# A change to a kernel

A Trainium2 kernel in Tile for eight cores. Each change is traced through the code before it is run; then its result is given, and at the end why.

## The inputs

From the reference program:

~~~python
kernel_name = 'mk_adj_seq_d1_adj_r2_a7f8b7'
~~~

The reference program's inputs, by name, type and shape, before any split over the cores:

~~~text
x: bfloat16 [8, 1024, 256]
adj: bfloat16 [8, 1024, 1024]
L0_gnn_Wq: bfloat16 [256, 256]
L0_gnn_bq: bfloat16 [256]
L0_gnn_Wk: bfloat16 [256, 256]
L0_gnn_bk: bfloat16 [256]
L0_gnn_Wv: bfloat16 [256, 256]
L0_gnn_bv: bfloat16 [256]
L0_gnn_Wo: bfloat16 [256, 256]
L0_gnn_bo: bfloat16 [256]
L0_gnn_gamma: bfloat16 [256]
L0_gnn_beta: bfloat16 [256]
~~~

## The kernel

This version passes the check below.

~~~python
import math
import concourse.bass as bass
from concourse import mybir
from concourse.libnrt import PhysicalAddress, get_dma_mask_from_physical
from concourse.masks import make_identity
BF = mybir.dt.bfloat16
F32 = mybir.dt.float32
AF = mybir.ActivationFunctionType
OP = mybir.AluOpType
N, D, H, DK = 1024, 256, 8, 32
NT = N // 128
NCH = 4
QT_PER = NT // NCH
SCALE = 1.0 / math.sqrt(DK)
def input_shard_spec():
    b = ("core_a", "core_b", "hbm")
    return {"x": (b, None, None), "adj": (b, None, None)}
def kernel(tc, ins, outs):
    nc = tc.nc
    x, adj, out = ins["x"][:, :, :], ins["adj"][:, :, :], outs[0][:, :, :]
    W = {k: ins["L0_gnn_W" + k][:, :] for k in "qkvo"}
    B = {k: ins["L0_gnn_b" + k][:] for k in "qkvo"}
    with (
        tc.tile_pool(name="const", bufs=1) as cp,
        tc.tile_pool(name="work", bufs=3) as wp,
        tc.tile_pool(name="small", bufs=4) as sp,
        tc.tile_pool(name="ps_s", bufs=2, space=bass.MemoryType.PSUM) as ps_s,
        tc.tile_pool(name="ps_o", bufs=2, space=bass.MemoryType.PSUM) as ps_o,
        tc.tile_pool(name="ps_m", bufs=2, space=bass.MemoryType.PSUM) as ps_m,
    ):
        xs = cp.tile([128, NT, D], BF, name="xs")
        xr = x[0].rearrange("(p t) d -> p t d", t=NT)
        nc.sync.dma_start(xs[:, 0:4, :], xr[:, 0:4, :])
        nc.scalar.dma_start(xs[:, 4:8, :], xr[:, 4:8, :])
        wn = {}
        for k, eng in zip("qkvo", (nc.sync, nc.scalar, nc.sync, nc.scalar)):
            wn[k] = cp.tile([128, 2, D], BF, name=f"wn_{k}")
            eng.dma_start(wn[k][:], W[k].rearrange("(a p) d -> p a d", p=128))
        bqk = cp.tile([128, 2, 2], BF, name="bqk")
        nc.gpsimd.dma_start(bqk[:, 0, :], B["q"].rearrange("(g p) -> p g", p=128))
        nc.gpsimd.dma_start(bqk[:, 1, :], B["k"].rearrange("(g p) -> p g", p=128))
        brow = cp.tile([1, 2, D], BF, name="brow")
        nc.gpsimd.dma_start(brow[:, 0, :], B["v"].unsqueeze(0))
        nc.gpsimd.dma_start(brow[:, 1, :], B["o"].unsqueeze(0))
        gb = cp.tile([128, 2, D], BF, name="gb")
        nc.gpsimd.dma_start(gb[:, 0, :], ins["L0_gnn_gamma"][:].unsqueeze(0).to_broadcast([128, D]))
        nc.gpsimd.dma_start(gb[:, 1, :], ins["L0_gnn_beta"][:].unsqueeze(0).to_broadcast([128, D]))
        ar = adj[0].rearrange("(p t) k -> p t k", t=NT)
        adjn = []
        for c in range(NCH):
            a = cp.tile([128, QT_PER, N], BF, name=f"adjn{c}")
            adjn.append(a)
            for t in range(QT_PER):
                (nc.sync if t == 0 else nc.scalar).dma_start(a[:, t, :], ar[:, c * QT_PER + t, :])
        ident = cp.tile([128, 128], BF, name="ident")
        make_identity(nc, ident[:])
        ones = cp.tile([1, 128], BF, name="ones")
        nc.vector.memset(ones[:], 1.0)
        mhalf = cp.tile([128, QT_PER], F32, name="mhalf")
        nc.vector.memset(mhalf[:], -0.5)
        v_sb = cp.tile([128, NT, H, DK + 1], BF, name="v_sb")
        nc.gpsimd.memset(v_sb[:], 1.0)
        wT = {}
        for k in "qkvo":
            wT[k] = cp.tile([128, 2, D], BF, name=f"wT_{k}")
        def weight_transpose(k):
            pt = ps_m.tile([128, 2, D], BF, name="m_ps", tag="m")
            for a in range(2):
                for b in range(2):
                    nc.tensor.transpose(
                        pt[:, a, b * 128 : (b + 1) * 128], wn[k][:, b, a * 128 : (a + 1) * 128], ident[:]
                    )
            nc.vector.tensor_copy(wT[k][:], pt[:])
        xT = cp.tile([128, 2, N], BF, name="xT")
        for half in range(2):
            pt = ps_m.tile([128, 2, 512], BF, name="m_ps", tag="m")
            for a in range(2):
                for i in range(4):
                    nc.tensor.transpose(
                        pt[:, a, i * 128 : (i + 1) * 128],
                        xs[:, half * 4 + i, a * 128 : (a + 1) * 128],
                        ident[:],
                    )
            nc.vector.tensor_copy(xT[:, :, half * 512 : (half + 1) * 512], pt[:])
        for k in "qk":
            weight_transpose(k)
        qkT = [cp.tile([128, 2, N], BF, name=f"qkT{i}") for i in range(2)]
        for g in range(2):
            for i, k in enumerate("qk"):
                pp = ps_s.tile([128, 2, 512], F32, name="s_ps", tag="s")
                for half in range(2):
                    for a in range(2):
                        nc.tensor.matmul(
                            pp[:, half, :],
                            wT[k][:, a, g * 128 : (g + 1) * 128],
                            xT[:, a, half * 512 : (half + 1) * 512],
                            start=(a == 0),
                            stop=(a == 1),
                        )
                dst = qkT[i][:, g, :].rearrange("p (h f) -> p h f", h=2)
                if i == 0:
                    nc.vector.tensor_scalar(dst, pp[:], bqk[:, i, g : g + 1], None, op0=OP.add)
                else:
                    nc.vector.tensor_scalar(dst, pp[:], bqk[:, i, g : g + 1], None, op0=OP.add)
        weight_transpose("v")
        for tp in range(4):
            pv = ps_o.tile([128, 2, D], F32, name="o_ps", tag="o")
            for j in range(2):
                t = tp * 2 + j
                for a in range(2):
                    nc.tensor.matmul(
                        pv[:, j, :], xT[:, a, t * 128 : (t + 1) * 128], wT["v"][:, a, :], start=(a == 0), stop=False
                    )
                nc.tensor.matmul(pv[:, j, :], ones[:], brow[:, 0, :], start=False, stop=True)
            nc.scalar.copy(
                v_sb[:, tp * 2 : tp * 2 + 2, :, 0:DK], pv[:].rearrange("p t (h d) -> p t h d", h=H)
            )
        weight_transpose("o")
        adjT = [cp.tile([128, NT, QT_PER, 128], BF, name=f"adjT{c}") for c in range(NCH)]
        def adj_part(c, hf):
            pt = ps_m.tile([128, 4, QT_PER, 128], BF, name="m_ps", tag="m")
            src = adjn[c][:].rearrange("p t (k j) -> p t j k", j=NT)
            for j in range(4):
                for t in range(QT_PER):
                    nc.tensor.transpose(pt[:, j, t, :], src[:, t, hf * 4 + j, :], ident[:])
            nc.vector.tensor_scalar(adjT[c][:, hf * 4 : hf * 4 + 4, :, :], pt[:], 1e-8, None, op0=OP.max)
        onat = [cp.tile([128, QT_PER, D], BF, name=f"onat{c}") for c in range(NCH)]
        ysb = [cp.tile([128, QT_PER, D], BF, name=f"ysb{c}") for c in range(NCH)]
        recv = [cp.tile([128, 8, QT_PER * D], BF, name=f"recv{c}") for c in range(NCH)]
        outv = out.rearrange("r (p t) d -> p r t d", t=NT)
        def tail(c):
            oT = sp.tile([128, 2, QT_PER, 128], BF, name="oT")
            pt = ps_m.tile([128, 2, QT_PER, 128], BF, name="m_ps", tag="m")
            for t in range(QT_PER):
                for a in range(2):
                    nc.tensor.transpose(pt[:, a, t, :], onat[c][:, t, a * 128 : (a + 1) * 128], ident[:])
            nc.vector.tensor_copy(oT[:], pt[:])
            py = ps_m.tile([128, QT_PER, D], F32, name="m_ps", tag="m")
            for t in range(QT_PER):
                nc.tensor.matmul(py[:, t, :], ident[:], xs[:, c * QT_PER + t, :], start=True, stop=False)
                nc.tensor.matmul(py[:, t, :], ones[:], brow[:, 1, :], start=False, stop=False)
                for a in range(2):
                    nc.tensor.matmul(py[:, t, :], oT[:, a, t, :], wT["o"][:, a, :], start=False, stop=(a == 1))
            st = sp.tile([128, QT_PER, 6], F32, name="st")
            mv = sp.tile([128, QT_PER, 2], F32, name="mv")
            rs = sp.tile([128, QT_PER], F32, name="rs")
            for t in range(QT_PER):
                nc.vector.bn_stats(st[:, t, :], py[:, t, :])
                nc.vector.bn_aggr(mv[:, t, :], st[:, t, :])
            nc.gpsimd.tensor_scalar(rs[:], mv[:, :, 1], 1e-5, None, op0=OP.add)
            nc.gpsimd.tensor_tensor(rs[:], rs[:], mhalf[:], op=OP.pow)
            z = sp.tile([128, QT_PER, D], BF, name="z")
            for t in range(QT_PER):
                nc.vector.tensor_scalar(
                    z[:, t, :], py[:, t, :], mv[:, t, 0:1], rs[:, t : t + 1], op0=OP.subtract, op1=OP.mult
                )
            nc.vector.tensor_tensor(z[:], z[:], gb[:, 0:1, :].to_broadcast([128, QT_PER, D]), op=OP.mult)
            nc.vector.tensor_tensor(ysb[c][:], z[:], gb[:, 1:2, :].to_broadcast([128, QT_PER, D]), op=OP.add)
        with tc.collective(
            replica_groups=[list(range(8))], shared_outs=[r[:] for r in recv], sems=NCH
        ) as cc:
            def exchange(c):
                for arm in tc.SwitchCoreId([mybir.EngineType.Pool, mybir.EngineType.SP], n=128):
                    me = arm.logical % 8
                    zero = next(
                        PhysicalAddress.from_phys(k)
                        for k in range(int(arm) // 8 * 8, int(arm) // 8 * 8 + 8)
                        if LOGICAL[k] % 8 == 0
                    )
                    if me:
                        cc.remote_dma(
                            recv[c][:, me, :],
                            ysb[c][:].rearrange("p t d -> p (t d)"),
                            remote_sem=cc.sems[c],
                            pid=zero.pnc,
                            routing_id=zero.rid,
                            dma_engine_mask=get_dma_mask_from_physical(arm.pa.phys, zero.phys),
                        )
                    else:
                        base = int(arm) // 8 * 8
                        total = sum(
                            bin(get_dma_mask_from_physical(k, zero.phys)).count("1")
                            for k in range(base, base + 8)
                            if k != zero.phys
                        )
                        if c == 0:
                            cc.wait_entry_barrier(synchronizes=[recv[0][:]])
                        cc.wait_inc(cc.sems[c], total, acquire=[recv[c][:]])
                        nc.sync.dma_start(
                            outv[:, 0, c * QT_PER : (c + 1) * QT_PER, :], ysb[c][:]
                        )
                        nc.sync.dma_start(
                            outv[:, 1:8, c * QT_PER : (c + 1) * QT_PER, :],
                            recv[c][:, 1:8, :].rearrange("p r (t d) -> p r t d", t=QT_PER),
                        )
            units = [(c, g, pr, kp) for c in range(NCH) for g in range(2) for pr in range(2) for kp in range(4)]
            sps, pms, ops = {}, {}, {}
            def score(i):
                c, g, pr, kp = units[i]
                s = ps_s.tile([128, 2, 2, 256], F32, name="s_ps", tag="s")
                for k2 in range(2):
                    for h in range(2):
                        r = (pr * 2 + h) * DK
                        kt = kp * 2 + k2
                        nc.tensor.matmul(
                            s[:, h, k2, :],
                            qkT[1][r : r + DK, g, kt * 128 : (kt + 1) * 128],
                            qkT[0][r : r + DK, g, c * 256 : (c + 1) * 256],
                            start=True,
                            stop=True,
                        )
                sps[i] = s
            def soft(i):
                c, g, pr, kp = units[i]
                pe = wp.tile([128, 2, 512], BF, name="pe")
                nc.scalar.activation(pe[:], sps.pop(i)[:].rearrange("p h k q -> p h (k q)"), AF.Exp, scale=SCALE)
                pm = wp.tile([128, 2, 2, QT_PER, 128], BF, name="pm")
                nc.vector.tensor_tensor(
                    pm[:].rearrange("p h k t q -> p h (k t q)"),
                    pe[:],
                    adjT[c][:, kp * 2 : kp * 2 + 2, :, :]
                    .rearrange("p k t q -> p (k t q)")
                    .unsqueeze(1)
                    .to_broadcast([128, 2, 512]),
                    op=OP.mult,
                )
                pms[i] = pm
            def pv(i):
                c, g, pr, kp = units[i]
                if pr == 0 and kp == 0:
                    ops[c, g] = ps_o.tile([128, QT_PER, 4, DK + 1], F32, name="o_ps", tag="o")
                o, pm = ops[c, g], pms.pop(i)
                for k2 in range(2):
                    for h in range(2):
                        for t in range(QT_PER):
                            first = pr == 0 and kp == 0 and k2 == 0 and h == 0 and t == 0
                            last = pr == 1 and kp == 3 and k2 == 1 and h == 1 and t == QT_PER - 1
                            nc.tensor.matmul(
                                o[:, t, pr * 2 + h, :],
                                pm[:, h, k2, t, :],
                                v_sb[:, kp * 2 + k2, g * 4 + pr * 2 + h, :],
                                start=first,
                                stop=last,
                                skip_group_check=True,
                            )
                if pr == 1 and kp == 3:
                    rc = sp.tile([128, QT_PER, 4, 1], F32, name="rc")
                    nc.vector.reciprocal(rc[:], o[:, :, :, DK : DK + 1])
                    nc.vector.tensor_tensor(
                        onat[c][:, :, g * 128 : (g + 1) * 128].rearrange("p t (h d) -> p t h d", h=4),
                        o[:, :, :, 0:DK],
                        rc[:].to_broadcast([128, QT_PER, 4, DK]),
                        op=OP.mult,
                    )
            adj_part(0, 0)
            adj_part(0, 1)
            score(0)
            score(1)
            n = len(units)
            for i in range(n):
                c, r = divmod(i, 16)
                soft(i)
                if i + 2 < n:
                    score(i + 2)
                if i >= 1:
                    pv(i - 1)
                if c + 1 < NCH and r in (8, 12):
                    adj_part(c + 1, (r - 8) // 4)
                if c and r == 3:
                    tail(c - 1)
                if c and r == 7:
                    exchange(c - 1)
            pv(n - 1)
            tail(NCH - 1)
            exchange(NCH - 1)
def _logical():
    from concourse.libnrt import ArmIdentity
    return [ArmIdentity(k, n=128).logical for k in range(128)]
LOGICAL = _logical()
~~~

## The check

Each version is built for the chip and then run in the instruction-level simulator with its race detector on. The run must end, and the outputs must be finite and agree with the reference within bounds. A version can fail by a data race, a semaphore race, a deadlock, NaN or inf, wrong values, a read of memory that it has not written, or a refusal by the build. The simulator fills memory that was never written with NaN and refuses most reads of bytes that still belong to an earlier tile. Tile gives a tile its slot at its first write; tiles of one tag take their slots in the order in which the code first writes them, while other ready work may be reordered; a deadlock over slots is found when the kernel is built. The race detector takes semaphore waits and drains, with what follows from them, as order. Queue order serves between TensorE's matmuls and transposes, except in the row-tile case below; on another engine it does not order a compute instruction's write after an earlier compute instruction's read, whatever the distance. It also counts as data races, when nothing orders them, two engines on one PSUM bank and 32-partition quadrant, reads included; two matmuls from different row tiles of one tiling mode into one bank and quadrant; and two Pool instructions in which different Q7 cores both read or both write the same 16 partitions, the cores being counted from each operand's start partition. A wait on an engine's compute instruction covers its earlier compute instructions. Most reads of SBUF or PSUM bytes last written under another tensor's name are refused, padding included.

## Change 1, to the kernel above

~~~diff
--- before.py
+++ after.py
@@ -1,7 +1,7 @@
 import math
 import concourse.bass as bass
 from concourse import mybir
-from concourse.libnrt import PhysicalAddress, get_dma_mask_from_physical
+from concourse.libnrt import ArmIdentity, PhysicalAddress, get_dma_mask_from_physical
 from concourse.masks import make_identity
 BF = mybir.dt.bfloat16
 F32 = mybir.dt.float32
@@ -9,9 +9,9 @@
 OP = mybir.AluOpType
 N, D, H, DK = 1024, 256, 8, 32
 NT = N // 128
-NCH = 4
-QT_PER = NT // NCH
+CH = [(0, 2), (2, 2), (4, 2), (6, 1), (7, 1)]
 SCALE = 1.0 / math.sqrt(DK)
+LOGICAL = [ArmIdentity(k, n=128).logical for k in range(128)]
 def input_shard_spec():
     b = ("core_a", "core_b", "hbm")
     return {"x": (b, None, None), "adj": (b, None, None)}
@@ -22,151 +22,183 @@
     B = {k: ins["L0_gnn_b" + k][:] for k in "qkvo"}
     with (
         tc.tile_pool(name="const", bufs=1) as cp,
-        tc.tile_pool(name="work", bufs=3) as wp,
-        tc.tile_pool(name="small", bufs=4) as sp,
-        tc.tile_pool(name="ps_s", bufs=2, space=bass.MemoryType.PSUM) as ps_s,
-        tc.tile_pool(name="ps_o", bufs=2, space=bass.MemoryType.PSUM) as ps_o,
-        tc.tile_pool(name="ps_m", bufs=2, space=bass.MemoryType.PSUM) as ps_m,
+        tc.tile_pool(name="work", bufs=4) as wp,
+        tc.tile_pool(name="small", bufs=3) as sp,
+        tc.tile_pool(name="ps_s", bufs=3, space=bass.MemoryType.PSUM) as ps_s,
+        tc.tile_pool(name="ps_o", bufs=1, space=bass.MemoryType.PSUM) as ps_o,
+        tc.tile_pool(name="ps_m", bufs=1, space=bass.MemoryType.PSUM) as ps_m,
     ):
-        xs = cp.tile([128, NT, D], BF, name="xs")
+        ident = cp.tile([128, 128], BF, name="ident")
+        make_identity(nc, ident[:])
         xr = x[0].rearrange("(p t) d -> p t d", t=NT)
-        nc.sync.dma_start(xs[:, 0:4, :], xr[:, 0:4, :])
-        nc.scalar.dma_start(xs[:, 4:8, :], xr[:, 4:8, :])
-        wn = {}
-        for k, eng in zip("qkvo", (nc.sync, nc.scalar, nc.sync, nc.scalar)):
-            wn[k] = cp.tile([128, 2, D], BF, name=f"wn_{k}")
+        ar = adj[0].rearrange("(p t) k -> p t k", t=NT)
+        xs = [cp.tile([128, 2, D], BF, name=f"xs{i}") for i in range(4)]
+        wn = {k: cp.tile([128, 2, D], BF, name=f"wn_{k}") for k in "qkvo"}
+        adjn = [cp.tile([128, nt, N], BF, name=f"adjn{c}") for c, (_, nt) in enumerate(CH)]
+        b8 = cp.tile([6, 128], BF, name="b8")
+        bo = cp.tile([1, D], BF, name="bo")
+        gb = cp.tile([128, 2, D], BF, name="gb")
+        def load_x(eng, i):
+            eng.dma_start(xs[i][:], xr[:, 2 * i : 2 * i + 2, :])
+        def load_w(eng, k):
             eng.dma_start(wn[k][:], W[k].rearrange("(a p) d -> p a d", p=128))
-        bqk = cp.tile([128, 2, 2], BF, name="bqk")
-        nc.gpsimd.dma_start(bqk[:, 0, :], B["q"].rearrange("(g p) -> p g", p=128))
-        nc.gpsimd.dma_start(bqk[:, 1, :], B["k"].rearrange("(g p) -> p g", p=128))
-        brow = cp.tile([1, 2, D], BF, name="brow")
-        nc.gpsimd.dma_start(brow[:, 0, :], B["v"].unsqueeze(0))
-        nc.gpsimd.dma_start(brow[:, 1, :], B["o"].unsqueeze(0))
-        gb = cp.tile([128, 2, D], BF, name="gb")
+        def load_adj(eng, c):
+            t0, nt = CH[c]
+            eng.dma_start(adjn[c][:], ar[:, t0 : t0 + nt, :])
+        load_x(nc.sync, 0)
+        load_w(nc.scalar, "k")
+        load_w(nc.sync, "q")
+        nc.scalar.dma_start(b8[0:2, :], B["q"].rearrange("(g p) -> g p", p=128))
+        nc.scalar.dma_start(b8[2:4, :], B["k"].rearrange("(g p) -> g p", p=128))
+        load_x(nc.sync, 1)
+        load_adj(nc.sync, 0)
+        load_w(nc.scalar, "v")
+        load_x(nc.sync, 2)
+        load_x(nc.sync, 3)
+        load_adj(nc.sync, 1)
+        nc.gpsimd.dma_start(b8[4:6, :], B["v"].rearrange("(g p) -> g p", p=128))
+        load_w(nc.sync, "o")
+        nc.gpsimd.dma_start(bo[:], B["o"].unsqueeze(0))
         nc.gpsimd.dma_start(gb[:, 0, :], ins["L0_gnn_gamma"][:].unsqueeze(0).to_broadcast([128, D]))
         nc.gpsimd.dma_start(gb[:, 1, :], ins["L0_gnn_beta"][:].unsqueeze(0).to_broadcast([128, D]))
-        ar = adj[0].rearrange("(p t) k -> p t k", t=NT)
-        adjn = []
-        for c in range(NCH):
-            a = cp.tile([128, QT_PER, N], BF, name=f"adjn{c}")
-            adjn.append(a)
-            for t in range(QT_PER):
-                (nc.sync if t == 0 else nc.scalar).dma_start(a[:, t, :], ar[:, c * QT_PER + t, :])
-        ident = cp.tile([128, 128], BF, name="ident")
-        make_identity(nc, ident[:])
-        ones = cp.tile([1, 128], BF, name="ones")
-        nc.vector.memset(ones[:], 1.0)
-        mhalf = cp.tile([128, QT_PER], F32, name="mhalf")
+        for c in range(2, len(CH)):
+            load_adj(nc.sync, c)
+        one = cp.tile([128, 128], BF, name="one")
+        nc.vector.memset(one[:], 1.0)
+        mone = cp.tile([128, 256], F32, name="mone")
+        nc.vector.memset(mone[:], -1.0)
+        mhalf = cp.tile([128, 2], F32, name="mhalf")
         nc.vector.memset(mhalf[:], -0.5)
-        v_sb = cp.tile([128, NT, H, DK + 1], BF, name="v_sb")
-        nc.gpsimd.memset(v_sb[:], 1.0)
-        wT = {}
-        for k in "qkvo":
-            wT[k] = cp.tile([128, 2, D], BF, name=f"wT_{k}")
-        def weight_transpose(k):
-            pt = ps_m.tile([128, 2, D], BF, name="m_ps", tag="m")
+        warm = sp.tile([128, 1], F32, name="warm")
+        nc.scalar.activation(warm[:], mhalf[:, 0:1], AF.Exp)
+        wT = {k: cp.tile([128, 2, D], BF, name=f"wT_{k}") for k in "qkvo"}
+        xT = [cp.tile([128, 2, 256], BF, name=f"xT{i}") for i in range(4)]
+        qT = [cp.tile([128, 2, nt * 128], BF, name=f"qT{c}") for c, (_, nt) in enumerate(CH)]
+        kT = [cp.tile([128, 2, 256], BF, name=f"kT{i}") for i in range(4)]
+        v_sb = [cp.tile([128, 2, D], BF, name=f"v{i}") for i in range(4)]
+        adjT = [cp.tile([128, NT, nt, 128], BF, name=f"adjT{c}") for c, (_, nt) in enumerate(CH)]
+        bT = cp.tile([128, 6], F32, name="bT")
+        bvT = cp.tile([128, 2], BF, name="bvT")
+        brow = cp.tile([1, D], BF, name="brow")
+        def ps(pool, shape, dt):
+            return (
+                ps_s.tile(shape, dt, name="s_ps", tag="s") if pool == "s" else ps_m.tile(shape, dt, name="m_ps", tag="m")
+            )
+        def evict(eng, dst, src, bias=None):
+            if eng is nc.scalar:
+                if bias is None:
+                    nc.scalar.copy(dst, src)
+                else:
+                    nc.scalar.activation(dst, src, AF.Identity, bias=bias)
+            elif bias is None:
+                nc.vector.tensor_copy(dst, src)
+            else:
+                nc.vector.tensor_scalar(dst, src, bias, None, op0=OP.add)
+        def w_part(k, gs, pool, eng):
+            pt = ps(pool, [128, 2, D], BF)
             for a in range(2):
-                for b in range(2):
+                for g in gs:
                     nc.tensor.transpose(
-                        pt[:, a, b * 128 : (b + 1) * 128], wn[k][:, b, a * 128 : (a + 1) * 128], ident[:]
-                    )
-            nc.vector.tensor_copy(wT[k][:], pt[:])
-        xT = cp.tile([128, 2, N], BF, name="xT")
-        for half in range(2):
-            pt = ps_m.tile([128, 2, 512], BF, name="m_ps", tag="m")
+                        pt[:, a, g * 128 : (g + 1) * 128], wn[k][:, g, a * 128 : (a + 1) * 128], ident[:]
+                    )
+            sl = slice(gs[0] * 128, (gs[-1] + 1) * 128)
+            evict(eng, wT[k][:, :, sl], pt[:, :, sl])
+        def x_part(i, pool, eng):
+            pt = ps(pool, [128, 2, 256], BF)
             for a in range(2):
-                for i in range(4):
+                for j in range(2):
                     nc.tensor.transpose(
-                        pt[:, a, i * 128 : (i + 1) * 128],
-                        xs[:, half * 4 + i, a * 128 : (a + 1) * 128],
-                        ident[:],
-                    )
-            nc.vector.tensor_copy(xT[:, :, half * 512 : (half + 1) * 512], pt[:])
-        for k in "qk":
-            weight_transpose(k)
-        qkT = [cp.tile([128, 2, N], BF, name=f"qkT{i}") for i in range(2)]
-        for g in range(2):
-            for i, k in enumerate("qk"):
-                pp = ps_s.tile([128, 2, 512], F32, name="s_ps", tag="s")
-                for half in range(2):
-                    for a in range(2):
-                        nc.tensor.matmul(
-                            pp[:, half, :],
-                            wT[k][:, a, g * 128 : (g + 1) * 128],
-                            xT[:, a, half * 512 : (half + 1) * 512],
-                            start=(a == 0),
-                            stop=(a == 1),
-                        )
-                dst = qkT[i][:, g, :].rearrange("p (h f) -> p h f", h=2)
-                if i == 0:
-                    nc.vector.tensor_scalar(dst, pp[:], bqk[:, i, g : g + 1], None, op0=OP.add)
-                else:
-                    nc.vector.tensor_scalar(dst, pp[:], bqk[:, i, g : g + 1], None, op0=OP.add)
-        weight_transpose("v")
-        for tp in range(4):
-            pv = ps_o.tile([128, 2, D], F32, name="o_ps", tag="o")
+                        pt[:, a, j * 128 : (j + 1) * 128], xs[i][:, j, a * 128 : (a + 1) * 128], ident[:]
+                    )
+            evict(eng, xT[i][:], pt[:])
+        def bias_part(pool):
+            pt = ps(pool, [128, 6], BF)
+            nc.tensor.transpose(pt[:, 0:4], b8[0:4, :], ident[0:4, 0:4])
+            nc.vector.tensor_copy(bT[:, 0:4], pt[:, 0:4])
+        def proj(dst, k, g, i, sl, pool, eng):
+            n = sl.stop - sl.start
+            pp = ps(pool, [128, n], F32)
+            for a in range(2):
+                nc.tensor.matmul(
+                    pp[:], wT[k][:, a, g * 128 : (g + 1) * 128], xT[i][:, a, sl], start=(a == 0), stop=(a == 1)
+                )
+            col = (0 if k == "q" else 2) + g
+            evict(eng, dst, pp[:], bias=bT[:, col : col + 1])
+        def k_part(i, g, pool, eng):
+            proj(kT[i][:, g, :], "k", g, i, slice(0, 256), pool, eng)
+        def q_part(c, g, pool, eng):
+            t0, nt = CH[c]
+            o = (t0 % 2) * 128
+            proj(qT[c][:, g, :], "q", g, t0 // 2, slice(o, o + nt * 128), pool, eng)
+        def v_part(i, pool, eng):
+            pv_ = ps(pool, [128, 2, D], F32)
             for j in range(2):
-                t = tp * 2 + j
                 for a in range(2):
                     nc.tensor.matmul(
-                        pv[:, j, :], xT[:, a, t * 128 : (t + 1) * 128], wT["v"][:, a, :], start=(a == 0), stop=False
-                    )
-                nc.tensor.matmul(pv[:, j, :], ones[:], brow[:, 0, :], start=False, stop=True)
-            nc.scalar.copy(
-                v_sb[:, tp * 2 : tp * 2 + 2, :, 0:DK], pv[:].rearrange("p t (h d) -> p t h d", h=H)
-            )
-        weight_transpose("o")
-        adjT = [cp.tile([128, NT, QT_PER, 128], BF, name=f"adjT{c}") for c in range(NCH)]
-        def adj_part(c, hf):
-            pt = ps_m.tile([128, 4, QT_PER, 128], BF, name="m_ps", tag="m")
+                        pv_[:, j, :], xT[i][:, a, j * 128 : (j + 1) * 128], wT["v"][:, a, :],
+                        start=(a == 0), stop=(a == 1),
+                    )
+            evict(eng, v_sb[i][:], pv_[:])
+        def brow_part(pool):
+            pt = ps(pool, [128, 6], BF)
+            nc.tensor.transpose(pt[:, 0:6], b8[:], ident[0:6, 0:6])
+            nc.vector.tensor_copy(bvT[:], pt[:, 4:6])
+            pb = ps(pool, [1, D], F32)
+            for a in range(2):
+                nc.tensor.matmul(pb[:], bvT[:, a : a + 1], wT["o"][:, a, :], start=(a == 0), stop=False)
+            nc.tensor.matmul(pb[:], one[0:1, 0:1], bo[:], start=False, stop=True)
+            nc.vector.tensor_copy(brow[:], pb[:])
+        def adj_part(c, hf, pool):
+            nt = CH[c][1]
+            nj = 8 // nt
+            pt = ps(pool, [128, nj, nt, 128], BF)
             src = adjn[c][:].rearrange("p t (k j) -> p t j k", j=NT)
-            for j in range(4):
-                for t in range(QT_PER):
-                    nc.tensor.transpose(pt[:, j, t, :], src[:, t, hf * 4 + j, :], ident[:])
-            nc.vector.tensor_scalar(adjT[c][:, hf * 4 : hf * 4 + 4, :, :], pt[:], 1e-8, None, op0=OP.max)
-        onat = [cp.tile([128, QT_PER, D], BF, name=f"onat{c}") for c in range(NCH)]
-        ysb = [cp.tile([128, QT_PER, D], BF, name=f"ysb{c}") for c in range(NCH)]
-        recv = [cp.tile([128, 8, QT_PER * D], BF, name=f"recv{c}") for c in range(NCH)]
+            for j in range(nj):
+                for t in range(nt):
+                    nc.tensor.transpose(pt[:, j, t, :], src[:, t, hf * nj + j, :], ident[:])
+            nc.vector.tensor_scalar(adjT[c][:, hf * nj : hf * nj + nj, :, :], pt[:], 1e-8, None, op0=OP.max)
+        oT = [cp.tile([128, 2, nt * 128], BF, name=f"oT{c}") for c, (_, nt) in enumerate(CH)]
+        ysb = [cp.tile([128, nt, D], BF, name=f"ysb{c}") for c, (_, nt) in enumerate(CH)]
+        recv = [cp.tile([128, 8, nt * D], BF, name=f"recv{c}") for c, (_, nt) in enumerate(CH)]
         outv = out.rearrange("r (p t) d -> p r t d", t=NT)
         def tail(c):
-            oT = sp.tile([128, 2, QT_PER, 128], BF, name="oT")
-            pt = ps_m.tile([128, 2, QT_PER, 128], BF, name="m_ps", tag="m")
-            for t in range(QT_PER):
-                for a in range(2):
-                    nc.tensor.transpose(pt[:, a, t, :], onat[c][:, t, a * 128 : (a + 1) * 128], ident[:])
-            nc.vector.tensor_copy(oT[:], pt[:])
-            py = ps_m.tile([128, QT_PER, D], F32, name="m_ps", tag="m")
-            for t in range(QT_PER):
-                nc.tensor.matmul(py[:, t, :], ident[:], xs[:, c * QT_PER + t, :], start=True, stop=False)
-                nc.tensor.matmul(py[:, t, :], ones[:], brow[:, 1, :], start=False, stop=False)
-                for a in range(2):
-                    nc.tensor.matmul(py[:, t, :], oT[:, a, t, :], wT["o"][:, a, :], start=False, stop=(a == 1))
-            st = sp.tile([128, QT_PER, 6], F32, name="st")
-            mv = sp.tile([128, QT_PER, 2], F32, name="mv")
-            rs = sp.tile([128, QT_PER], F32, name="rs")
-            for t in range(QT_PER):
+            t0, nt = CH[c]
+            last = c == len(CH) - 1
+            py = ps("m", [128, nt, D], F32)
+            for t in range(nt):
+                tt = t0 + t
+                nc.tensor.matmul(py[:, t, :], ident[:], xs[tt // 2][:, tt % 2, :], start=True, stop=False)
+                nc.tensor.matmul(py[:, t, :], one[0:1, :], brow[:], start=False, stop=False)
+                for g in range(2):
+                    nc.tensor.matmul(
+                        py[:, t, :], oT[c][:, g, t * 128 : (t + 1) * 128], wT["o"][:, g, :],
+                        start=False, stop=(g == 1),
+                    )
+            st = sp.tile([128, nt, 6], F32, name="st")
+            mv = sp.tile([128, nt, 2], F32, name="mv")
+            rs = sp.tile([128, nt], F32, name="rs")
+            for t in range(nt):
                 nc.vector.bn_stats(st[:, t, :], py[:, t, :])
                 nc.vector.bn_aggr(mv[:, t, :], st[:, t, :])
-            nc.gpsimd.tensor_scalar(rs[:], mv[:, :, 1], 1e-5, None, op0=OP.add)
-            nc.gpsimd.tensor_tensor(rs[:], rs[:], mhalf[:], op=OP.pow)
-            z = sp.tile([128, QT_PER, D], BF, name="z")
-            for t in range(QT_PER):
+            nc.vector.tensor_scalar(rs[:], mv[:, :, 1], 1e-5, None, op0=OP.add)
+            nc.gpsimd.tensor_tensor(rs[:], rs[:], mhalf[:, 0:nt], op=OP.pow)
+            z = sp.tile([128, nt, D], BF, name="z")
+            for t in range(nt):
                 nc.vector.tensor_scalar(
                     z[:, t, :], py[:, t, :], mv[:, t, 0:1], rs[:, t : t + 1], op0=OP.subtract, op1=OP.mult
                 )
-            nc.vector.tensor_tensor(z[:], z[:], gb[:, 0:1, :].to_broadcast([128, QT_PER, D]), op=OP.mult)
-            nc.vector.tensor_tensor(ysb[c][:], z[:], gb[:, 1:2, :].to_broadcast([128, QT_PER, D]), op=OP.add)
+            eng = nc.vector if last else nc.gpsimd
+            eng.tensor_tensor(z[:], z[:], gb[:, 0:1, :].to_broadcast([128, nt, D]), op=OP.mult)
+            eng.tensor_tensor(ysb[c][:], z[:], gb[:, 1:2, :].to_broadcast([128, nt, D]), op=OP.add)
         with tc.collective(
-            replica_groups=[list(range(8))], shared_outs=[r[:] for r in recv], sems=NCH
+            replica_groups=[list(range(8))], shared_outs=[r[:] for r in recv], sems=len(CH)
         ) as cc:
             def exchange(c):
+                t0, nt = CH[c]
                 for arm in tc.SwitchCoreId([mybir.EngineType.Pool, mybir.EngineType.SP], n=128):
                     me = arm.logical % 8
-                    zero = next(
-                        PhysicalAddress.from_phys(k)
-                        for k in range(int(arm) // 8 * 8, int(arm) // 8 * 8 + 8)
-                        if LOGICAL[k] % 8 == 0
-                    )
+                    base = int(arm) // 8 * 8
+                    zero = next(PhysicalAddress.from_phys(k) for k in range(base, base + 8) if LOGICAL[k] % 8 == 0)
                     if me:
                         cc.remote_dma(
                             recv[c][:, me, :],
@@ -177,7 +209,6 @@
                             dma_engine_mask=get_dma_mask_from_physical(arm.pa.phys, zero.phys),
                         )
                     else:
-                        base = int(arm) // 8 * 8
                         total = sum(
                             bin(get_dma_mask_from_physical(k, zero.phys)).count("1")
                             for k in range(base, base + 8)
@@ -186,94 +217,136 @@
                         if c == 0:
                             cc.wait_entry_barrier(synchronizes=[recv[0][:]])
                         cc.wait_inc(cc.sems[c], total, acquire=[recv[c][:]])
+                        nc.sync.dma_start(outv[:, 0, t0 : t0 + nt, :], ysb[c][:])
                         nc.sync.dma_start(
-                            outv[:, 0, c * QT_PER : (c + 1) * QT_PER, :], ysb[c][:]
+                            outv[:, 1:8, t0 : t0 + nt, :],
+                            recv[c][:, 1:8, :].rearrange("p r (t d) -> p r t d", t=nt),
                         )
-                        nc.sync.dma_start(
-                            outv[:, 1:8, c * QT_PER : (c + 1) * QT_PER, :],
-                            recv[c][:, 1:8, :].rearrange("p r (t d) -> p r t d", t=QT_PER),
-                        )
-            units = [(c, g, pr, kp) for c in range(NCH) for g in range(2) for pr in range(2) for kp in range(4)]
+            bats = []
+            for c, (t0, nt) in enumerate(CH):
+                for g in range(2):
+                    nb = 2 * nt
+                    bats += [(c, g, i, nb) for i in range(nb)]
             sps, pms, ops = {}, {}, {}
-            def score(i):
-                c, g, pr, kp = units[i]
-                s = ps_s.tile([128, 2, 2, 256], F32, name="s_ps", tag="s")
-                for k2 in range(2):
-                    for h in range(2):
-                        r = (pr * 2 + h) * DK
-                        kt = kp * 2 + k2
+            def score(b):
+                c, g, i, nb = bats[b]
+                nt = CH[c][1]
+                nk = NT // nb
+                s = [ps_s.tile([128, 2, nk, nt * 128], F32, name="s_ps", tag="s") for _ in range(2)]
+                for k2 in range(nk):
+                    kt = i * nk + k2
+                    for h in range(4):
+                        r = h * DK
                         nc.tensor.matmul(
-                            s[:, h, k2, :],
-                            qkT[1][r : r + DK, g, kt * 128 : (kt + 1) * 128],
-                            qkT[0][r : r + DK, g, c * 256 : (c + 1) * 256],
+                            s[h // 2][:, h % 2, k2, :],
+                            kT[kt // 2][r : r + DK, g, (kt % 2) * 128 : (kt % 2) * 128 + 128],
+                            qT[c][r : r + DK, g, :],
                             start=True,
                             stop=True,
                         )
-                sps[i] = s
-            def soft(i):
-                c, g, pr, kp = units[i]
-                pe = wp.tile([128, 2, 512], BF, name="pe")
-                nc.scalar.activation(pe[:], sps.pop(i)[:].rearrange("p h k q -> p h (k q)"), AF.Exp, scale=SCALE)
-                pm = wp.tile([128, 2, 2, QT_PER, 128], BF, name="pm")
-                nc.vector.tensor_tensor(
-                    pm[:].rearrange("p h k t q -> p h (k t q)"),
-                    pe[:],
-                    adjT[c][:, kp * 2 : kp * 2 + 2, :, :]
-                    .rearrange("p k t q -> p (k t q)")
-                    .unsqueeze(1)
-                    .to_broadcast([128, 2, 512]),
-                    op=OP.mult,
-                )
-                pms[i] = pm
-            def pv(i):
-                c, g, pr, kp = units[i]
-                if pr == 0 and kp == 0:
-                    ops[c, g] = ps_o.tile([128, QT_PER, 4, DK + 1], F32, name="o_ps", tag="o")
-                o, pm = ops[c, g], pms.pop(i)
-                for k2 in range(2):
-                    for h in range(2):
-                        for t in range(QT_PER):
-                            first = pr == 0 and kp == 0 and k2 == 0 and h == 0 and t == 0
-                            last = pr == 1 and kp == 3 and k2 == 1 and h == 1 and t == QT_PER - 1
+                sps[b] = s
+            def soft(b):
+                c, g, i, nb = bats[b]
+                nt = CH[c][1]
+                nk = NT // nb
+                pe = wp.tile([128, 4, 512], BF, name="pe")
+                s = sps.pop(b)
+                for pr in range(2):
+                    nc.scalar.activation(
+                        pe[:, 2 * pr : 2 * pr + 2, :], s[pr][:].rearrange("p h k q -> p h (k q)"), AF.Exp, scale=SCALE
+                    )
+                pm = wp.tile([128, 4, nk, nt * 128], BF, name="pm")
+                hs = [slice(0, 4)] if 0 < b < len(bats) - 1 else [slice(0, 2), slice(2, 4)]
+                for sl in hs:
+                    nc.vector.tensor_tensor(
+                        pm[:, sl].rearrange("p h k q -> p h (k q)"),
+                        pe[:, sl, :],
+                        adjT[c][:, i * nk : (i + 1) * nk, :, :]
+                        .rearrange("p k t q -> p (k t q)")
+                        .unsqueeze(1)
+                        .to_broadcast([128, sl.stop - sl.start, 512]),
+                        op=OP.mult,
+                    )
+                pms[b] = pm
+            def pv(b):
+                c, g, i, nb = bats[b]
+                nt = CH[c][1]
+                nk = NT // nb
+                q = nt * 128
+                if i == 0:
+                    ops[c, g] = ps_o.tile([128, 2, q], F32, name="o_ps", tag="o")
+                o, pm = ops[c, g], pms.pop(b)
+                for k2 in range(nk):
+                    kt = i * nk + k2
+                    for kind in range(2):
+                        for h in range(4):
+                            vs = v_sb[kt // 2][:, kt % 2, (g * 4 + h) * DK : (g * 4 + h + 1) * DK]
                             nc.tensor.matmul(
-                                o[:, t, pr * 2 + h, :],
-                                pm[:, h, k2, t, :],
-                                v_sb[:, kp * 2 + k2, g * 4 + pr * 2 + h, :],
-                                start=first,
-                                stop=last,
+                                o[h * DK : (h + 1) * DK, kind, :],
+                                one[:, 0:DK] if kind else vs,
+                                pm[:, h, k2, :],
+                                start=(i == 0 and k2 == 0 and kind == 0),
+                                stop=(i == nb - 1 and k2 == nk - 1 and kind == 1),
                                 skip_group_check=True,
                             )
-                if pr == 1 and kp == 3:
-                    rc = sp.tile([128, QT_PER, 4, 1], F32, name="rc")
-                    nc.vector.reciprocal(rc[:], o[:, :, :, DK : DK + 1])
-                    nc.vector.tensor_tensor(
-                        onat[c][:, :, g * 128 : (g + 1) * 128].rearrange("p t (h d) -> p t h d", h=4),
-                        o[:, :, :, 0:DK],
-                        rc[:].to_broadcast([128, QT_PER, 4, DK]),
-                        op=OP.mult,
-                    )
-            adj_part(0, 0)
-            adj_part(0, 1)
+                if i == nb - 1:
+                    last = c == len(CH) - 1
+                    os_ = sp.tile([128, 2, q], F32, name="os")
+                    nc.vector.tensor_copy(os_[:], o[:])
+                    rc = sp.tile([128, q], F32, name="rc")
+                    nc.gpsimd.tensor_tensor(rc[:], os_[:, 1, :], mone[:, 0:q], op=OP.pow)
+                    (nc.vector if last else nc.gpsimd).tensor_tensor(oT[c][:, g, :], os_[:, 0, :], rc[:], op=OP.mult)
+            S_, V_ = nc.scalar, nc.vector
+            bias_part("m")
+            w_part("k", [0], "s", V_)
+            x_part(0, "s", S_)
+            w_part("q", [0], "s", V_)
+            k_part(0, 0, "s", V_)
+            q_part(0, 0, "s", S_)
             score(0)
+            x_part(1, "m", S_)
+            k_part(1, 0, "m", V_)
             score(1)
-            n = len(units)
-            for i in range(n):
-                c, r = divmod(i, 16)
-                soft(i)
-                if i + 2 < n:
-                    score(i + 2)
-                if i >= 1:
-                    pv(i - 1)
-                if c + 1 < NCH and r in (8, 12):
-                    adj_part(c + 1, (r - 8) // 4)
-                if c and r == 3:
-                    tail(c - 1)
-                if c and r == 7:
-                    exchange(c - 1)
+            adj_part(0, 0, "m")
+            w_part("v", [0, 1], "m", V_)
+            v_part(0, "m", V_)
+            soft(0)
+            todo = {
+                0: [lambda: x_part(2, "m", V_), lambda: k_part(2, 0, "m", V_)],
+                1: [lambda: x_part(3, "m", V_), lambda: k_part(3, 0, "m", V_), lambda: v_part(1, "m", V_)],
+                2: [lambda: adj_part(0, 1, "m"), lambda: w_part("k", [1], "m", V_), lambda: w_part("q", [1], "m", V_)],
+                3: [lambda: v_part(2, "m", V_), lambda: k_part(0, 1, "m", V_), lambda: q_part(0, 1, "m", V_)],
+                4: [lambda: v_part(3, "m", V_), lambda: k_part(1, 1, "m", V_), lambda: k_part(2, 1, "m", V_)],
+                5: [lambda: k_part(3, 1, "m", V_), lambda: q_part(1, 0, "m", V_), lambda: adj_part(1, 0, "m")],
+                6: [lambda: w_part("o", [0, 1], "m", V_), lambda: adj_part(1, 1, "m"), lambda: q_part(1, 1, "m", V_)],
+                7: [lambda: brow_part("m")],
+            }
+            def add(b, *fs):
+                todo.setdefault(b, []).extend(fs)
+            first = {c: min(b for b in range(len(bats)) if bats[b][0] == c) for c in range(len(CH))}
+            for c in range(2, len(CH)):
+                nb = bats[first[c]][3]
+                f = first[c]
+                add(f - 4, lambda c=c: q_part(c, 0, "m", V_))
+                add(f - 3, lambda c=c: adj_part(c, 0, "m"))
+                if CH[c][1] == 2:
+                    add(f - 2, lambda c=c: adj_part(c, 1, "m"))
+                add(f - 2, lambda c=c: q_part(c, 1, "m", V_))
+            for c in range(1, len(CH)):
+                add(first[c] + 2, lambda c=c: tail(c - 1))
+                add(first[c] + 3, lambda c=c: exchange(c - 1))
+            n = len(bats)
+            for b in range(n):
+                if b:
+                    soft(b)
+                if b == 0:
+                    pass
+                elif b + 1 < n:
+                    score(b + 1)
+                if b:
+                    pv(b - 1)
+                for f in todo.get(b, []):
+                    f()
             pv(n - 1)
-            tail(NCH - 1)
-            exchange(NCH - 1)
-def _logical():
-    from concourse.libnrt import ArmIdentity
-    return [ArmIdentity(k, n=128).logical for k in range(128)]
-LOGICAL = _logical()
+            tail(len(CH) - 1)
+            exchange(len(CH) - 1)
~~~

### Trace

**Step 1. The diff in order.**
- Imports and constants: `NCH`/`QT_PER` give way to `CH` (five chunks of 2, 2, 2, 1, 1 row tiles). `LOGICAL` moves up.
- Pools: work 4, small 3, `ps_s` 3, `ps_o` 1, `ps_m` 1.
- Loads: `xs` is split into tiles. `b8` [6,128], `bo` and `gb` are loaded. `one`, `mone`, `mhalf` are set by memset, and a warm Exp is added.
- Setup becomes helpers: `w_part`, `x_part`, `bias_part`, `proj`, `v_part`, `brow_part`, `adj_part`.
- `tail` reads `oT` directly, and some elementwise work moves to Pool.
- `exchange` uses five semaphores and `t0, nt`.
- `score` makes two `s` tiles per batch for four heads. `pv` writes 32-partition column tiles of `o`, with a ones product for the denominators.
- The main loop runs `soft`, `score`, `pv`, then the `todo` list.

**Step 2. PSUM space.** An `s` tile is 2·512·4 = 4096 bytes, two banks; three slots take six. `o` is at most 2·256·4 = 2048 bytes, one bank. The largest `m` tile is 2 KiB (`py`, `v_part`, and `adj_part` with 8·128·2). Six, one and one make eight banks, so it fits exactly.

**Step 3. Do the row tiles of `score` share a bank?** `s[h // 2][:, h % 2, k2, :]` has 512 fp32 per head, so head h has a bank to itself. The four row tiles 0, 32, 64, 96 land in four different banks. A slot taken again waits for the Exp that read it. This closes.

**Step 4. Slots of tag `s`.** `score(0)` takes two slots and `score(1)` wants two more out of three. Its second tile waits for the release of score(0)'s first tile, which the Exp of `soft(0)` frees. That Exp depends on score(0) alone. No cycle follows here, although `soft(0)` is written later. The single `m` slot passes from helper to helper after each evict, and in `brow_part` `pt` is free once `bvT` is copied.

**Step 5. Accumulation in `pv`.** `start=(i == 0 and k2 == 0 and kind == 0)` is set once per head, and each head owns one quadrant. The Trainium skill's PSUM page says first_mm clears the bits of the bank over the quadrants written, so the `kind == 1` columns then find clear bits and overwrite. Later products add. The flags hold.

**Step 6. Schedule of the batches.** Chunks 0 to 2 have 8 batches each with nb = 4, nk = 2; chunks 3 and 4 have 4 each with nb = 2, nk = 4. `first` = 0, 8, 16, 24, 28, and n = 32. A middle trip: chunk 2 has f = 16, with `q_part` at 12, `adj_part` at 13 and 14, `q_part` g = 1 at 14. `score(16)` runs at b = 15 and `soft(16)` at 16, so the writers come first. For chunk 4, f = 28: `q_part` at 24 and 26, adjacency at 25; `score(28)` is at 27. The late trips are covered. Chunk 1 has its parts at 5 and 6, ahead of `score(8)` at b = 7.

**Step 7. The first trips: is each operand written before its read?**
- Before the loop: `kT[0]`, `kT[1]` for g = 0, `qT[0]` g = 0, `adj_part(0, 0)`, `v_part(0)`, `soft(0)`.
- b = 0: `todo[0]` writes `xT[2]` and `kT[2]` g = 0.
- b = 1: `soft(1)` reads `adjT[0][:, 2:4]`. `adj_part(0, 0)` has nt = 2, nj = 4, and wrote `[:, 0:4]`, so this read is covered. `score(2)` reads `kT[2]`, written. `pv(0)` reads `v_sb[0]`, written. `todo[1]` then writes `xT[3]`, `kT[3]` g = 0, `v_sb[1]`.
- b = 2: `soft(2)` has i = 2, nk = 2 and reads `adjT[c][:, i * nk : (i + 1) * nk, :, :]`, that is `adjT[0][:, 4:6]`. Its only writer is `adj_part(0, 1, "m")`, found in `todo[2]`, which runs after `soft(2)` in the same trip. The read comes first in the code.

**Step 8. Can reordering rescue that read?** The dependencies follow the order of the code, so the later write is a write after a read and is held behind it. The multiply on VectorE therefore reads bytes that no instruction has written on any schedule. The tile sits in `const` with one slot and belongs to nothing earlier.

**Step 9. Are there others of the same kind?**
- b = 3: `score(4)` has g = 1, i = 0 and reads `kT[0][:, 1]` and `qT[0][:, 1]`. Their writers `k_part(0, 1)` and `q_part(0, 1)` are in `todo[3]`, after it.
- b = 3: `pv(2)` has kt 4 and 5 and reads `v_sb[2]`. Its writer `v_part(2)` is in `todo[3]`, after it. Here the whole tile has had no write at all, so it has not yet been given a slot.
- b = 4: `score(5)` reads `kT[1]` g = 1 and `pv(3)` reads `v_sb[3]`, both written in `todo[4]` afterwards.
- b = 5: `score(6)` reads `kT[2]` g = 1, written in `todo[4]`, which is in time. `score(7)` at b = 6 reads `kT[3]` g = 1, from `todo[5]`, also in time.

So the faults are confined to trips 2 to 4.

**Step 10. Biases and tail.** `bias_part` transposes four rows of `b8`, giving columns q0, q1, k0, k1, which match `col`. `brow` is bv·Wo plus bo; it is equivalent because the weights sum to one after normalisation. It is written at b = 7, and the first `tail` is at b = 10. Pool's compute reads only SBUF, `os_`, `mone`, `rc`, `rs`, `mhalf`, `z` and `gb` among it. `rc` by `pow` with -1 is the reciprocal of a positive sum. These hold.

**Step 11. Exchange.** Semaphore c is waited for its own total, with `acquire=[recv[c][:]]`, and `outv` slices use `t0 : t0 + nt`, which cover 0 to 8. The builder's handling of the collective is not printed.

**Step 12. Weighing.** The reads of `adjT[0][:, 4:6]`, `kT[0]`/`kT[1]`, `qT[0]` and the wholly unwritten `v_sb[2]` and `v_sb[3]` precede their writers in the code and are certain on every schedule. The forecast is a read of memory never written. The NaN fill would follow from it if the read itself were let through, and a build stuck on the slotless `v_sb[2]` is a lesser possibility. No race stands ahead of it.

Verdict before the run: it reads memory that it has not written, or goes out of bounds (chance of passing: 3 in 100).

### Result

The version read memory that it had not written, or went out of bounds.

~~~text
concourse.bass_interp.WorkerFailure: Worker process crashed during simulation: 1 (exit code 1), 2 (exit code 1), 3 (exit code 1), 4 (exit code 1), 5 (exit code 1), 6 (exit code 1), 7 (exit code 1), 8 (exit code 1)
Worker 1 raised RuntimeError: Attempt to read data for sbuf tensor adjT0_181 (id: 48) accessed memory that's uninitialized
(The other workers' errors are in this exception's `raised`, and on stderr.)
~~~

## Trying a fix

Steps 7 to 9 found this fault. Worker 1's message names `adjT0_181`, the tile `adjT[0]`, which `soft(2)` reads before `adj_part(0, 1, "m")` in `todo[2]` writes its second half. The same slip for `kT`, `qT` and `v_sb` in trips 3 and 4 calls for running each trip's list first.

~~~diff
--- before.py
+++ after.py
@@ -338,4 +338,6 @@
             n = len(bats)
             for b in range(n):
+                for f in todo.get(b, []):
+                    f()
                 if b:
                     soft(b)
@@ -346,6 +348,4 @@
                 if b:
                     pv(b - 1)
-                for f in todo.get(b, []):
-                    f()
             pv(n - 1)
             tail(len(CH) - 1)
~~~

Each list now precedes the reads of its own trip, so the halves of `adjT[0]`, the g = 1 projections and `v_sb[2]`, `v_sb[3]` are written in time. The tails still follow the `pv` calls that finish their `oT`, and no space total changes. A fault beyond the first bad read may show, in the exchange or in the values. The single `m` slot always waits on work written earlier, so a new deadlock looks unlikely. Chance of passing: 83 in 100.

The patched version passed the check.

The run confirms that the moved lists close the reads of steps 7 to 9 and bring no new error; the patched version was not run on a chip. The patch cures the fault and keeps the spread setup. Each list, tails and exchanges included, now stands before its trip's `soft`, `score` and `pv`, which is more than the early trips needed. Moving single writers one list earlier in `todo` would be another place to mend.

## Why change 1 failed

The rule comes from the check and the message: most reads, this multiply's among them, need an earlier write. Tile takes dependencies from the order of the code. Before the change, the projections were all written ahead of the loop, and `adj_part` for a chunk ran before the loop or during the previous chunk.

A chip would be harmed too (not run): by the code's order the multiply takes whatever those SBUF bytes held, so the weights are wrong.

The trace in hindsight. The forecast was right. Step 7 decided it by tracing `soft(2)` to its only writer in `todo[2]`. Step 9's further reads recount correctly, and the patched version has none of them. The one error printed, worker 1's, stopped at `adjT0`, so the failing run shows nothing of those later faults. Step 11 rests on the collective's handling, which is not printed; the patched version's pass shows no fault there. The result settles step 12's doubt whether the build would stop first on the slotless `v_sb[2]`: the workers reached simulation.

To carry over. When setup work is spread over the trips of a software-pipelined loop, list for each trip what it reads before its deferred work runs, and check that every writer stands earlier in the code; Tile orders by the code as written and will not move a late writer ahead of its reader.
